# A change to a kernel

A Trainium2 kernel in raw Bass. Each change is traced through the code before it is run; then its result is given, and at the end why.

## The inputs

From the reference program:

~~~python
kernel_name = 'mk_audio_tower_d1_tok_aud1d512_r4_b42581'
~~~

The reference program's inputs, by name, type and shape:

~~~text
x: float32 [32, 120000]
L0_attn_nu: float32 [128]
L0_attn_theta: float32 [128]
L0_attn_gamma_real: float32 [128]
L0_attn_gamma_imag: float32 [128]
L0_ffn_Wr: float32 [128, 8]
L0_ffn_W1: float32 [8, 128, 512]
L0_ffn_b1: float32 [8, 512]
L0_ffn_W2: float32 [8, 512, 128]
L0_ffn_b2: float32 [8, 128]
~~~

## The kernel

This version passes the check below. Parts that the changes do not touch are left out, as marked.

~~~python
from contextlib import ExitStack
import numpy as np
import concourse.bass as bass
from concourse import mybir
ALU = mybir.AluOpType
ACT = mybir.ActivationFunctionType
AX = mybir.AxisListType
F32 = mybir.dt.float32
F16 = mybir.dt.float16
I32 = mybir.dt.int32
U16 = mybir.dt.uint16
P = 128
D = 128
ROWS, SAMPLES = 32, 120000
FRAMES = SAMPLES // D + 1
TAIL = SAMPLES % D
CHUNKS = 8
L = 120
LAST = FRAMES - (CHUNKS - 1) * L
HB = ROWS // 2
COLS = HB * CHUNKS
PADDED = L * CHUNKS
EPS = 1e-5
E, F, CAP = 8, 512, 1024
FC = F // P
# ... lines 26 to 32 stand in the diff
ROUNDS = 8
# ... lines 34 to 40 stand in the diff
WEAVES = D // WOVEN
SHIFTS = 30
PIECE = 5
REACH = L - SHIFTS + P
LAG = L - 1 + P
DVE_TILES = 8
ACT_TILES = 4
ACT_MID, ACT_END = DVE_TILES + ACT_TILES // 2, DVE_TILES + ACT_TILES
ACT_GROUPS = 3
# ... lines 50 to 55 left out
def constants():
    k, t = np.arange(D)[:, None].astype(np.float64), np.arange(D)[None, :].astype(np.float64)
    scale = np.full((D, 1), np.sqrt(2.0 / D))
    scale[0, 0] = np.sqrt(1.0 / D)
    basis = (scale * np.cos(np.pi * (2.0 * t + 1.0) * k / (2.0 * D))).astype(np.float32)
    p = np.arange(P)
    times = np.concatenate([np.arange(L + 1), np.arange(L - 1, -1, -1)])
# ... lines 63 to 68 left out
    parts = {
        "basis_t": basis.T,
        "identity": np.eye(P),
        "times": np.tile(times, (P, 1)),
# ... lines 73 to 92 left out
class Steps:
    def __init__(self, eng):
        self.eng, self.n, self.base = eng, 0, 0
    def one(self):
        self.n += 1
        return 1
    def all(self):
        return self.base + self.n
    def loop(self, start, end, per, peel=False):
        at = self.n
        first = start
        if peel:
            yield start
            assert self.n == at + per, (self.n - at, per)
            first = start + 1
        with self.eng.Fori(first, end) as i:
            self.base, self.n = i * per + (at - start * per), 0
            yield i
            assert self.n == per, (self.n, per)
        self.base, self.n = 0, at + (end - start) * per
def turns(eng, start, end, peel=False):
    if peel:
        yield start
        start += 1
    with eng.Fori(start, end) as i:
        yield i
def due(value):
    return not isinstance(value, int) or value > 0
def build(nc, x, nu, theta, gamma_r, gamma_i, Wr, W1, b1, W2, b2, out):
    table, at = constants()
    const_dram = nc.inline_tensor(table, name="constants").ap()
    zeros_dram = nc.inline_tensor(np.zeros((HB, D - TAIL), np.float32), name="zeros").ap()
# ... lines 125 to 132 stand in the diff
        def sb(name, shape, dt=F32):
            return ctx.enter_context(nc.sbuf_tensor(name, shape, dt))
        const = sb("const", [P, NC1])
        cut = {n: const[:, a:b] for n, (a, b) in at.items() if b <= NC1}
        wr_c = sb("wr_c", [P, E])
        mu = sb("mu", [P, 3])
        state_w = sb("state_w", [L, D, 2])
        powers = sb("powers", [P, HB])
        hid_all = sb("hid", [P, COLS, D])
        hid = hid_all[0:L]
        xn_all = sb("xn", [P, D, COLS])
        xn = xn_all[0:L + 2]
# ... lines 145 to 148 left out
            "p (j w) -> p j w", w=WOVEN)
        xin_all = sb("xin", [P, 2, HB, D])
# ... lines 151 to 161 stand in the diff
        e2 = sb("e2", [P, 2, COLS])
        s2 = sb("s2", [P, 2, COLS])
        carry = sb("carry", [P, 2, HB])
# ... lines 165 to 174 left out
        def take(where, words):
            region, n = free[where]
            free[where][1] = n + words
            assert n + words <= region.shape[1], where
            return region[:, n:n + words]
# ... lines 180 to 186 stand in the diff
            "p (s f n) -> p s f n", s=2, f=FC)
        gone = take("xn", TB * L).rearrange("p (a b) -> p a b", b=L)
        normed_at = free["xn"][1]
# ... lines 190 to 196 stand in the diff
        keep = take("xin", TB * L // 2).bitcast(F16).rearrange("p (a b) -> p a b", b=L)
        rank = take("xn", TB * (L + 2) // 2).bitcast(F16).rearrange("p (a b) -> p a b", b=L + 2)
        slots = take("setup", CAP)
        slots16 = take("xin", CAP // 2).bitcast(F16)
        onehot = ring_all[:, :, :, :].rearrange("p a b c -> p (a b c)")[:, 0:2 * CAP].bitcast(F16).rearrange(
            "p (s a b) -> p s a b", s=2, a=2)
        in_front = take("xin", TB * (L + 2) // 2).bitcast(F16).rearrange("p (a b) -> p a b", b=L + 2)
# ... lines 204 to 214 left out
        limits = take("xin", TB).bitcast(F16).rearrange("p (a b) -> p a b", b=TB)
        scores, parts, weight = (take("setup", E * SLOT_TILES).rearrange("p (e m) -> p e m", m=SLOT_TILES)
                                 for _ in range(3))
        counts = sb("counts", [P, 4], F16)
        normed = xn_all[:, :, :].rearrange("p a b -> p (a b)")[
            :, normed_at:normed_at + 2 * SLOT_TILES * D].rearrange("p (s m d) -> p s m d", s=2, m=SLOT_TILES)
        marked = take("xin", 4 * L).rearrange("p (a b) -> p a b", b=L)
# ... lines 222 to 229 stand in the diff
            return 6 if q and e < E - 1 else 7
        def sem(name):
            return ctx.enter_context(nc.semaphore(name))
# ... lines 233 to 245 left out
        wr_ready = sem("wr_ready")
# ... lines 247 to 250 left out
        dve_own = sem("dve_own")
# ... lines 252 to 261 left out
        xn_pool = sem("xn_pool")
        e_ready = sem("e_ready")
        e_copied = sem("e_copied")
        s_ready = sem("s_ready")
        y_ready = sem("y_ready")
# ... lines 267 to 282 stand in the diff
        gone_in = sem("gone_in")
        sum_ready = sem("sum_ready")
# ... lines 285 to 319 left out
        e_moved = [sem(f"e_moved{group}") for group in range(3)]
# ... lines 321 to 327 stand in the diff
            return bass.AP(x.tensor, c * (L * D) + h * HB * SAMPLES, [[D, rows], [SAMPLES, HB], [1, D]])
        def out_rows(h, c, rows):
            return bass.AP(out.tensor, c * (L * D) + h * HB * FRAMES * D, [[D, rows], [FRAMES * D, HB], [1, D]])
        R_, ANG, RED, SIN, COS, Q = (setup[:, n, 0:NT] for n in range(6))
# ... lines 332 to 334 left out
        def _(sp):
# ... lines 336 to 338 left out
            sp.dma_start(wr_c[:, :], Wr).then_inc(wr_in, 16)
            step = ring_all[:, 0, 0, :].ap[0][0]
            def shifted_kernels(piece):
                first = piece * PIECE
# ... lines 343 to 347 left out
            def state_answers():
                sp.dma_start(bass.AP(answers.tensor, 0, [[P * WOVEN, WEAVES], [WEAVES * P * WOVEN, 2], [1, P * WOVEN]]),
                             bass.AP(woven.tensor, woven.offset + LAG * WOVEN,
                                     [[WOVEN * step, WEAVES], [P * WOVEN, 2], [1, P * WOVEN]])).then_inc(toeplitz_out, 16)
            def weights(e, slot):
                sp.dma_start(w1_ring[:, slot], bass.AP(W1.tensor, e * (D * F) + slot * D * F,
# ... lines 354 to 364 stand in the diff
                        if c >= 2:
# ... lines 366 to 407 left out
                def move_ends(g):
                    first, end = GROUPS[g]
                    sp.wait_ge(e_copied, 8 * h + end // 16)
                    for ri in range(2):
                        sp.dma_start(e2[first:end, ri, :],
                                     ends[ri:97 + ri:32, first // 16:end // 16]).then_inc(e_moved[g], 16)
                def move_states(g):
                    first, end = GROUPS[g]
                    sp.wait_ge(s_ready, 3 * h + g + 1)
                    for ri in range(2):
                        sp.dma_start(xn[L + ri:L + ri + 1, first:end, :], s2[first:end, ri, :]).then_inc(s_moved[g], 16)
# ... lines 419 to 432 left out
                else:
                    sp.dma_start(b2_all[:, :, :].rearrange("p e d -> p (e d)"),
                                 bass.AP(b2.tensor, 0, [[0, P], [1, E * D]])).then_inc(vectors_in, 16)
                    sp.dma_start(wr_all[:, :, :].rearrange("p d e -> p (d e)"),
                                 bass.AP(Wr.tensor, 0, [[0, P], [1, E * D]])).then_inc(vectors_in, 16)
                    sp.dma_start(b1_rows[:, :], b1.rearrange("e (f p) -> (e f) p", p=P)).then_inc(vectors_in, 16)
# ... lines 439 to 477 stand in the diff
                             ).then_inc(gone_in, 16)
# ... lines 479 to 482 left out
            with sp.Fori(1, E // 2) as i:
# ... lines 484 to 487 left out
        def _(act):
# ... lines 489 to 492 left out
            act.activation(R_, cut["times"], ACT.Exp, scale=par[:, 5:6]).then_inc(decay_ready, 1)
# ... lines 494 to 497 left out
            for h in range(2):
                def copy_xt(n, G):
                    act.wait_ge(xt_ready, G + 1)
                    if due(G - 1):
                        act.wait_ge(h_ready, G - 1)
                    act.activation(xt[:, n % 2], banks[:, n % 2, 0:4 * L].rearrange("p (a b) -> p a b", a=4),
                                   ACT.Copy).then_inc(xt_copied, 1)
                def copy_h(n, slot, G, cc):
                    act.wait_ge(h_ready, G + 1)
                    act.activation(hid[:, bass.ds(cc * (2 * HB) + (HB * slot + 4 * n), 4), :],
                                   banks[0:L, 2 + n % 4, :].rearrange("p (a b) -> p a b", a=4),
                                   ACT.Copy).then_inc(h_copied, 1)
                def normalise(c, slot, first, last):
                    if first == DVE_TILES:
                        act.wait_ge(nb_ready, c + (CHUNKS * h + 1))
                    for b in range(first, last):
                        ins = act.activation(xn[0:L, :, bass.ds(c * HB + b, 1)].rearrange("p k a -> p (k a)"),
                                             hid[:, bass.ds(c * HB + b, 1), :].rearrange("p a k -> p (a k)"),
                                             ACT.Identity, bias=small[:, slot, 6, b:b + 1],
                                             scale=small[:, slot, 4, b:b + 1])
                    if last == ACT_END:
                        ins.then_inc(xn_act, 1)
                def chunk(cc, slot, first=False, last=False):
                    G0 = 8 * cc + (4 * slot + 32 * h)
                    for n in range(4):
                        if not (last and n == 3):
                            copy_xt(n + 1, G0 + (n + 1))
                        copy_h(n, slot, G0 + n, cc)
# ... lines 526 to 534 stand in the diff
                    act.wait_ge(woven_ready, 2)
                    for w in range(1, WOVEN):
                        act.wait_ge(shift_ready, w)
# ... lines 538 to 543 stand in the diff
                if h == 0:
                    for n in range(2):
                        act.wait_ge(turned_tables, n + 1)
                        act.activation(state_w[:, :, n], banks[0:L, 6 + n, 0:D], ACT.Copy).then_inc(state_w_ready, 1)
                chunk(CHUNKS // 2 - 1, 0)
                chunk(CHUNKS // 2 - 1, 1, last=True)
                normalise(CHUNKS - 1, 1, DVE_TILES, ACT_END)
                for r in range(8):
# ... lines 552 to 598 stand in the diff
                for i in turns(act, 0, ROUNDS // 2):
                    for k in range(2):
                        act.wait_ge(trials_ready, 2 * i + ((ROUNDS + 1) * phase + k + 1))
                        act.activation(marks_act, source, ACT.Sign, scale=-1.0, bias=trial[:, k, 2:3],
                                       accum_out=sc[:, 7:8]).then_inc(sign_ready, 1)
                        act.wait_ge(sign_ready, 2 * i + (ROUNDS * phase + k + 1))
                        act.activation(counts[:, 2:3], sc[:, 7:8], ACT.Identity, scale=0.5, bias=sc[:, 6:7]
# ... lines 606 to 608 left out
            act.activation(b1_cols[:, :], banks[:, 2, 0:E * FC], ACT.Copy).then_inc(b1_ready, 1)
# ... lines 610 to 617 left out
            for e in range(E):
                for g in range(2):
                    n = 2 * e + g
                    act.wait_ge(ft_ready, n + 1)
                    act.activation(xt_all[:, g], banks[:, 0, :], ACT.Copy).then_inc(ft_copied, 1)
# ... lines 623 to 631 left out
        def _(pe):
            pe.wait_ge(const_in, 16)
            pe.wait_ge(wr_in, 16)
            pe.matmul(banks[:, 2, 0:E], cut["ones"], wr_c[:, :], start=True, stop=True).then_inc(wr_sum, 1)
            pe.wait_ge(wr_ready, 1)
            for h in range(2):
                def turn(n, G, cc, x1):
# ... lines 639 to 642 left out
                    if due(G - 1):
                        pe.wait_ge(xt_copied, G - 1)
                    for i in range(4):
                        mm = pe.transpose(banks[:, n % 2, i * L:(i + 1) * L], xin[:, n // 4, 4 * (n % 4) + i, :],
                                          cut["identity"][0:L, 0:L])
                    mm.then_inc(xt_ready, 1)
                def dct(n, G):
                    pe.wait_ge(xt_copied, G + 1)
                    if due(G - 3):
                        pe.wait_ge(h_copied, G - 3)
                    for i in range(4):
                        mm = pe.matmul(banks[0:L, 2 + n % 4, i * D:(i + 1) * D], xt[:, n % 2, i, :],
                                       cut["basis_t"], start=True, stop=True)
                    mm.then_inc(h_ready, 1)
# ... lines 657 to 678 left out
                if h == 0:
                    pe.wait_ge(tables_ready, 2)
                    pe.wait_ge(woven_ready, WOVEN + 1)
                    for n, src in enumerate((ANG, RED)):
                        pe.transpose(banks[0:L, 6 + n, 0:D], src[:, L + 1:NT],
                                     cut["identity"]).then_inc(turned_tables, 1)
                eight(CHUNKS // 2 - 1, 112 * h + 112)
                pe.wait_ge(state_w_ready, 2)
                pe.wait_ge(xn_dve, CHUNKS * (h + 1) - 1)
# ... lines 688 to 694 stand in the diff
                    first, end = next(group for group in GROUPS if 16 * r < group[1])
                    for i in range(4):
                        for j in range(4):
                            k = first + (end - first) // 4 * j + 4 * (r - first // 16) + i
                            mm = pe.matmul(banks[32 * j:32 * j + 2, 6 + r % 2, i * COLS:(i + 1) * COLS - HB],
                                           state_w[:, k, :], xn[0:L, k, 0:COLS - HB], start=True, stop=True)
                    mm.then_inc(e_ready, 1)
                def products(i):
                    for n in range(8):
# ... lines 704 to 706 left out
                        if due(8 * i + (n + 32 * h - 3)):
                            pe.wait_ge(y_added, 8 * i + (n + 32 * h - 3))
                        for q in range(4):
                            mm = pe.matmul(banks[0:L, 2 + n % 4, q * COLS:(q + 1) * COLS],
# ... lines 711 to 713 left out
                        mm.then_inc(y_ready, 1)
                pe.wait_ge(xn_dve, CHUNKS * (h + 1))
                pe.wait_ge(xn_act, CHUNKS * (h + 1))
                pe.wait_ge(xn_pool, CHUNKS * (h + 1))
                for i in range(D // TURN):
                    pe.wait_ge(s_moved[min(i, 2)], 32 * (h + 1))
# ... lines 720 to 771 stand in the diff
            pe.wait_ge(vectors_in, 64)
            pe.transpose(banks[:, 2, 0:E * FC], b1_rows[:, :],
                         cut["identity"][0:E * FC, 0:E * FC]).then_inc(b1_turned, 1)
            pe.wait_ge(sum_ready, 1)
            pe.matmul(banks[:, 3, 0:1], cut["group"], sc[:, 4:5], start=True, stop=True).then_inc(sum_spread, 1)
            for phase in range(2):
                for i in turns(pe, 0, ROUNDS):
# ... lines 779 to 790 left out
            pe.matmul(banks[:, 6, 16:32], cut["ones"], tot[:, 0, :], start=False, stop=True).then_inc(offsets_ready, 1)
            def ranks(e, q):
# ... lines 793 to 798 left out
                for m in range(4):
                    for half in range(2):
                        mm = pe.matmul(banks[:, rank_bank(e, q), m * (L + 2):(m + 1) * (L + 2)],
# ... lines 802 to 804 left out
            def ffn_turn(n):
                if n < 2 * E:
# ... lines 807 to 809 left out
                    for m in range(4):
                        mm = pe.transpose(banks[:, 0, m * P:(m + 1) * P], normed[:, n // 2 % 2, 4 * (n % 2) + m, :],
# ... lines 812 to 820 left out
            for n in range(2 * E + 1):
# ... lines 822 to 835 left out
                if n:
# ... lines 837 to 842 left out
                    for m in range(4):
                        for f in range(FC):
                            mm = pe.matmul(banks[:, 5 + g, m * D:(m + 1) * D], acts[:, g, f, m * P:(m + 1) * P],
                                           w2_ring[:, e % 2, f, :], start=f == 0, stop=f == FC - 1)
                    mm.then_inc(down_ready, 1)
        @block.vector
        def _(dve):
            own = Steps(dve)
            dve.memset(banks[0:98, 6:8, :], 0.0)
            dve.memset(s2[:, :, 0:HB], 0.0)
# ... lines 853 to 858 stand in the diff
            dve.wait_ge(const_in, 16)
            dve.tensor_scalar(ANG, cut["times"], par[:, 1:2], None, ALU.mult).then_inc(dve_own, own.one())
            for n, (dst, quarter) in enumerate(((RED, 0.0), (ANG, 0.25))):
# ... lines 862 to 865 left out
                src = ANG
                for part in (C1, C2, C3):
                    dve.wait_ge(dve_own, own.all())
                    dve.scalar_tensor_tensor(dst, Q, -part, src, ALU.mult, ALU.add).then_inc(dve_own, own.one())
                    src = dst
                if n:
                    dve.wait_ge(dve_own, own.all())
                    dve.tensor_scalar(dst, dst, float(np.pi / 2), None, ALU.add).then_inc(dve_own, own.one())
                dve.wait_ge(dve_own, own.all())
                dve.tensor_scalar(dst, dst, PI_IN, -PI_IN, ALU.min, ALU.max).then_inc(reduced_ready, 1)
# ... lines 876 to 909 left out
            def moments(slot, ready, between=lambda step: None):
# ... lines 911 to 913 left out
                diff, total, var, mean_sum, _, mean = (small[:, slot, n, :] for n in range(6))
# ... lines 915 to 927 left out
            for h in range(2):
# ... lines 929 to 940 left out
                def front(cc, slot, first=False):
                    c = 2 * cc + slot
                    it = c + CHUNKS * h
# ... lines 944 to 969 left out
                def states(g):
                    part = slice(*GROUPS[g])
# ... lines 972 to 980 left out
                    for c in range(2, CHUNKS):
# ... lines 982 to 986 left out
                        for ri in range(2):
                            m = (2, 0)[ri]
                            dve.scalar_tensor_tensor(state(ri, c), state(1, c - 1), mu[part, m:m + 1],
                                                     carry[part, ri, :], ALU.mult, ALU.add).then_inc(dve_own, own.one())
                    dve.wait_ge(dve_own, own.all())
                    dve.nop().then_inc(s_ready, 1)
                def add_products(i):
                    for n in range(8):
                        dve.wait_ge(y_ready, 8 * i + (n + 32 * h + 1))
                        rows = hid[:, :, bass.ds(i * TURN + 4 * n, 4)]
                        dve.tensor_tensor(rows, rows, banks[0:L, 2 + n % 4, :].rearrange("p (k n) -> p n k", k=4),
                                          ALU.add).then_inc(y_added, 1)
# ... lines 999 to 1004 left out
                dve.wait_ge(y_added, 32 * (h + 1))
                def rows_moments(cc, slot):
                    c = 2 * cc + slot
                    it = c + CHUNKS * h
                    for n in range(4):
                        halves_stats(c, slot, n)
# ... lines 1011 to 1023 stand in the diff
            dve.memset(keep[:, :, 0:1], 0.0).then_inc(dve_own, own.one())
            for n, name in enumerate(("base_high", "base_low")):
                dve.tensor_copy(rank[:, :, L + n:L + n + 1].rearrange("p (h e) a -> p h (e a)", h=2),
                                cut[name].unsqueeze(2).broadcast_to([P, 2, E])).then_inc(dve_own, own.one())
# ... lines 1028 to 1037 stand in the diff
            dve.wait_ge(peak_turned, 1)
            dve.tensor_copy(mrow[:, :], banks[0:1, 0, 0:P]).then_inc(peak_row, 1)
            dve.wait_ge(peak_spread, 1)
            dve.tensor_tensor(mall, banks[:, 1, 0:P], cut["group"], ALU.mult).then_inc(dve_own, own.one())
            dve.wait_ge(dve_own, own.all())
            dve.tensor_tensor(mall, mall, cut["other_group"], ALU.add).then_inc(dve_own, own.one())
# ... lines 1044 to 1046 left out
            dve.tensor_scalar(far, far, -1.0, sc[:, 1:2], ALU.mult, ALU.add).then_inc(far_ready, 1)
            prefix, delta, wanted_below = trial[:, 0, 3:4], sc[:, 3:4], sc[:, 9:10]
            dve.memset(sc[:, 6:7], SEG / 2.0).then_inc(dve_own, own.one())
# ... lines 1050 to 1053 left out
            for phase, source in enumerate((upper, lower)):
                dve.tensor_copy(trial[:, 0, :], cut["trials"][:, 0:4]).then_inc(trials_ready, 1)
# ... lines 1056 to 1118 left out
            for half in range(2):
                part = slice(half * E, (half + 1) * E)
# ... lines 1121 to 1159 left out
            def choose(e):
                for q in range(2):
                    dve.wait_ge(row_ready, 2 * e + q + 1)
                    rows = banks[:, rank_bank(e, q), 0:4 * (L + 2)].rearrange("p (m t) -> p m t", m=4)
# ... lines 1164 to 1178 left out
            def prepare(e):
# ... lines 1180 to 1186 left out
                diff, total, half_var, mean_sum, rstd, mean, shift = (
# ... lines 1188 to 1223 left out
            def collect(e):
                for g in range(2):
                    dve.wait_ge(down_ready, 2 * e + g + 1)
                    dve.tensor_tensor(adds[:, e * SLOT_TILES + 4 * g:e * SLOT_TILES + 4 * g + 4, :],
                                      banks[:, 5 + g, :].rearrange("p (m d) -> p m d", m=4),
                                      b2_all[:, e:e + 1, :].broadcast_to([P, 4, D]), ALU.add).then_inc(down_copied, 1)
            def weigh(e, g):
                if g == 0:
                    dve.wait_ge(weight_ready, e + 1)
                    dve.tensor_tensor(weight[:, e, :], parts[:, e, :],
                                      spread[:, 3, e:e + 1].broadcast_to([P, SLOT_TILES]), ALU.mult).then_inc(dve_own, own.one())
                    dve.wait_ge(dve_own, own.all())
                dve.wait_ge(down_copied, 2 * e + g + 1)
                dst = adds[:, e * SLOT_TILES + 4 * g:e * SLOT_TILES + 4 * g + 4, :]
# ... lines 1238 to 1256 left out
        def _(pool):
            pool.memset(natural[:, :], float(np.e)).then_inc(powers_ready, 1)
            pool.memset(powers[:, :], -0.5).then_inc(powers_ready, 1)
# ... lines 1260 to 1266 stand in the diff
                        pool.wait_ge(var_ready, it + 1)
                        pool.tensor_tensor(small[:, slot, 4, :], small[:, slot, 2, :], powers[0:L, :],
                                           ALU.pow).then_inc(rstd_ready, 1)
                        pool.wait_ge(rstd_ready, it + 1)
# ... lines 1271 to 1290 stand in the diff
            rows = out.rearrange("b f d -> (b f) d")
            def find(e):
                if e > 1:
                    pool.wait_ge(found_in[e % 2], 128 * (e // 2))
                for m in range(SLOT_TILES):
                    pool.wait_ge(index_ready, 2 * e + m // 4 + 1)
                    n = e * SLOT_TILES + m
# ... lines 1298 to 1304 left out
            def add(e):
                if e:
                    pool.wait_ge(added, 128 * e)
                for m in range(SLOT_TILES):
                    pool.wait_ge(adds_ready, 2 * e + m // 4 + 1)
                    n = e * SLOT_TILES + m
                    pool.indirect_dma_start(rows, bass.IndirectOffsetOnAxis(ap=index[:, n:n + 1], axis=0),
                                            adds[:, n, :], None, compute_op=ALU.add, oob_is_err=True,
                                            bounds_check=ROWS * FRAMES - 1).then_inc(added, 16)
# ... lines 1314 to 1320 stand in the diff
            find(E - 1)
# ... lines 1322 to 1346 left out
~~~

## The check

Each version is built for the chip and then run in the instruction-level simulator with its race detector on. The run must end, and the outputs must be finite and agree with the reference within bounds. A version can fail by a data race, a semaphore race, a deadlock, NaN or inf, wrong values, a read of memory that it has not written, or a refusal by the build. The simulator fills memory that was never written with NaN and refuses most reads of bytes that still belong to an earlier tile. The race detector takes semaphore waits and drains, with what follows from them, as order. Queue order serves between TensorE's matmuls and transposes, except in the row-tile case below; on another engine it does not order a compute instruction's write after an earlier compute instruction's read, whatever the distance. It also counts as data races, when nothing orders them, two engines on one PSUM bank and 32-partition quadrant, reads included; two matmuls from different row tiles of one tiling mode into one bank and quadrant; and two Pool instructions in which different Q7 cores both read or both write the same 16 partitions, the cores being counted from each operand's start partition. A wait on an engine's compute instruction covers its earlier compute instructions. Most reads of SBUF or PSUM bytes last written under another tensor's name are refused, padding included.

## Change 1, to the kernel above

~~~diff
--- before.py
+++ after.py
@@ -26,7 +26,6 @@
 GROUPS = ((0, 32), (32, 64), (64, 128))
 SEGS = P // E
 SEG = ROWS * PADDED // SEGS
-ROWS_SEG = ROWS // SEGS
 FAR = 1e38
 PACK = 4096.0
 PACK_ROUND = 1.5 * 2.0**23 * PACK
@@ -34,7 +33,6 @@
 SLOT_TILES = CAP // P
 RANKED_FIRST = 6
 PREPARED_FIRST = 3
-ROWS_FIRST = 3
 RING, SLOTS = 8, 4
 TURN = RING * SLOTS
 WOVEN = 2
@@ -125,8 +123,6 @@
     toeplitz = nc.dram_tensor("toeplitz", [SHIFTS, WEAVES, REACH * WOVEN], F32).ap()
     answers = nc.dram_tensor("answers", [2, WEAVES, P * WOVEN], F32).ap()
     away_dram = nc.dram_tensor("away", [E, ROWS * PADDED], F32).ap()
-    scales_dram = nc.dram_tensor("scales", [ROWS * PADDED], F32).ap()
-    logits_dram = nc.dram_tensor("logits", [E, ROWS * PADDED], F32).ap()
     NC1 = at["slots_row"][0]
     NT = 2 * L + 1
     with ExitStack() as ctx:
@@ -151,11 +147,12 @@
         xin = xin_all[0:L]
         xt_all = sb("xt", [P, 2, 4 * D])
         xt = xt_all[:, :, 0:4 * L].rearrange("p s (a b) -> p s a b", a=4)
-        staged = sb("staged", [L, 3, 4, D])
+        centre = sb("centre", [L, HB - ACT_END, D])
+        wr_place = sb("wr_place", [P, 4, 4, E])
+        far = sb("far", [P, SEG])[:, :]
+        wide = sb("wide", [L, 2, HB, E])
         stats = sb("stats", [L, 2, HB, 6])
         small = sb("small", [L, 2, 7, HB])
-        lstage = sb("lstage", [P, 2, 4 * L])
-        scales = cut["times"][0:HB, 0:2 * L].rearrange("p (s t) -> p s t", s=2)
         setup = sb("setup", [P, 6, L + P])
         par = sb("par", [P, 6])
         ends = xin_all[:, :, :, :].rearrange("p a b c -> p (a b c)").rearrange("p (r i n) -> p r i n", r=D // 16, i=4)
@@ -180,7 +177,7 @@
         TB = 2 * E
         found = take("hid", E * SLOT_TILES * D).rearrange("p (a b) -> p a b", b=D)
         adds = take("hid", E * SLOT_TILES * D).rearrange("p (a b) -> p a b", b=D)
-        far = take("xn", SEG)
+        take("xn", SEG)
         seen = take("xn", SEG)
         take("xn", 2 * FC * 512 - 2 * SEG)
         acts = xn_all[:, :, :].rearrange("p a b -> p (a b)")[:, 0:2 * FC * 512].rearrange(
@@ -190,7 +187,7 @@
         work = [take("xn", TB * L) for _ in range(4)]
         upper, lower = (work[0].bitcast(U16)[:, n * SEG:(n + 1) * SEG] for n in range(2))
         marks = [seen.bitcast(U16)[:, n * SEG:(n + 1) * SEG] for n in range(2)]
-        far_scale, marks_act = work[1][:, 0:SEG], work[1].bitcast(U16)[:, 0:SEG]
+        marks_act = work[1].bitcast(U16)[:, 0:SEG]
         exps = work[2][:, 0:SEG]
         below, equal, n_below, n_equal = (
             room.bitcast(F16)[:, 0:TB * L].rearrange("p (a b) -> p a b", b=L) for room in work)
@@ -222,8 +219,8 @@
         place = sb("place", [P, 3, 4])
         base2 = sb("base2", [P, 4, 2])
         index = sb("index", [P, E * SLOT_TILES], I32)
-        fstats = sb("fstats", [P, SLOT_TILES, 6])
-        fsmall = sb("fsmall", [P, 3, 7, SLOT_TILES])
+        fstats = take("xn", SLOT_TILES * 6).rearrange("p (m n) -> p m n", m=SLOT_TILES)
+        fsmall = take("xn", 3 * 7 * SLOT_TILES).rearrange("p (s n m) -> p s n m", s=3, n=7)
         natural = sb("natural", [P, SLOT_TILES])
         banks = ctx.enter_context(nc.psum_tensor("banks", [P, 8, 512], F32))
         def rank_bank(e, q):
@@ -267,16 +264,15 @@
         y_added = sem("y_added")
         var2_ready = sem("var2_ready")
         rstd2_ready = sem("rstd2_ready")
-        staged_act = sem("staged_act")
-        staged_pool = sem("staged_pool")
         t2_ready = sem("t2_ready")
         l_part = sem("l_part")
         t2_copied = sem("t2_copied")
         scales_turned = sem("scales_turned")
-        l_copied = sem("l_copied")
-        rows_out = sem("rows_out")
+        placed = sem("placed")
+        far_copied = sem("far_copied")
+        wide_ready = sem("wide_ready")
+        raw_copied = sem("raw_copied")
         vectors_in = sem("vectors_in")
-        logits_in = sem("logits_in")
         far_ready = sem("far_ready")
         lower_ready = sem("lower_ready")
         far_out = sem("far_out")
@@ -321,7 +317,7 @@
         s_moved = [sem(f"s_moved{group}") for group in range(3)]
         x_in = [sem(f"x_in{slot}") for slot in range(2)]
         ring_in = [sem(f"ring_in{slot}") for slot in range(SLOTS)]
-        l_out = [sem(f"l_out{slot}") for slot in range(2)]
+        rows_out = [sem(f"rows_out{part}") for part in range(2)]
         weights_in = [sem(f"weights_in{slot}") for slot in range(2)]
         found_in = [sem(f"found_in{slot}") for slot in range(2)]
         def frames(h, c, rows):
@@ -354,11 +350,6 @@
                                                        [[F, D], [1, F]])).then_inc(weights_in[slot], 16)
                 sp.dma_start(w2_ring[:, slot], bass.AP(W2.tensor, e * (D * F) + slot * D * F,
                                                        [[D, P], [P * D, FC], [1, D]])).then_inc(weights_in[slot], 16)
-            def load_logits(half):
-                for dst, src, step in ((far_scale, scales_dram, 0), (far, logits_dram, ROWS * PADDED)):
-                    sp.dma_start(dst[half * P // 2:(half + 1) * P // 2, :],
-                                 bass.AP(src.tensor, half * (SEGS // 2) * SEG, [[SEG, SEGS // 2], [step, E], [1, SEG]])
-                                 ).then_inc(logits_in, 16)
             for h in range(2):
                 if h == 0:
                     for c in range(CHUNKS - 2):
@@ -439,39 +430,17 @@
                     sp.dma_start(slots, const_dram[:, NC1:NC1 + CAP]).then_inc(vectors_in, 16)
                     for slot in range(2):
                         weights(0, slot)
-                    sp.wait_ge(l_out[0], 80 * CHUNKS // 2)
-                    sp.wait_ge(l_out[1], 80 * CHUNKS // 2)
-                    sp.wait_ge(y_ready, 64)
-                    load_logits(0)
-                def store_logits(c, slot):
-                    for j in range(4):
-                        sp.dma_start(
-                            bass.AP(logits_dram.tensor, c * L + (h * HB + 4 * j) * PADDED,
-                                    [[ROWS * PADDED, E], [PADDED, 4], [1, L]]),
-                            lstage[32 * j:32 * j + E, slot, :].rearrange("p (b t) -> p b t", b=4),
-                        ).then_inc(l_out[slot], 16)
-                    sp.dma_start(bass.AP(scales_dram.tensor, c * L + h * HB * PADDED, [[PADDED, HB], [1, L]]),
-                                 scales[:, slot, :]).then_inc(l_out[slot], 16)
                 sp.wait_ge(y_added, 32 * (h + 1))
                 def store_rows(c):
                     rows = LAST if c == CHUNKS - 1 else L
-                    sp.dma_start(out_rows(h, c, rows), hid[0:rows, HB * c:HB * (c + 1), :]).then_inc(rows_out, 16)
-                for c in range(ROWS_FIRST):
+                    sp.dma_start(out_rows(h, c, rows), hid[0:rows, HB * c:HB * (c + 1), :]).then_inc(rows_out[c // 4], 16)
+                for c in range(CHUNKS):
                     store_rows(c)
-                for c in range(CHUNKS):
-                    sp.wait_ge(l_copied, c + (CHUNKS * h + 1))
-                    store_logits(c, c % 2)
-                    if c + ROWS_FIRST < CHUNKS:
-                        store_rows(c + ROWS_FIRST)
-            sp.wait_ge(rows_out, 16 * 16)
-            sp.wait_ge(l_out[0], 80 * 8)
-            sp.wait_ge(l_out[1], 80 * 8)
-            sp.wait_ge(y_ready, 64)
-            load_logits(1)
             sp.wait_ge(far_ready, 1)
-            sp.dma_start(bass.AP(away_dram.tensor, 0, [[SEG, SEGS], [ROWS * PADDED, E], [1, SEG]]),
-                         far).then_inc(far_out, 16)
-            sp.wait_ge(far_out, 16)
+            for h in range(2):
+                sp.dma_start(bass.AP(away_dram.tensor, h * HB * PADDED, [[PADDED, HB], [ROWS * PADDED, E], [1, PADDED]]),
+                             far[:, h * PADDED:(h + 1) * PADDED]).then_inc(far_out, 16)
+            sp.wait_ge(far_out, 32)
             for half in range(2):
                 sp.dma_start(gone[:, half * E:(half + 1) * E, :],
                              bass.AP(away_dram.tensor, half * P * L, [[L, P], [ROWS * PADDED, E], [1, L]])
@@ -526,9 +495,11 @@
                         if n >= 2 and not first:
                             normalise(2 * cc + (slot - 1), 1 - slot, *((DVE_TILES, ACT_MID), (ACT_MID, ACT_END))[n - 2])
                 if h:
-                    act.wait_ge(rows_out, 16 * CHUNKS)
                     act.wait_ge(l_part, 4 * CHUNKS)
                 copy_xt(0, 32 * h)
+                if h:
+                    act.wait_ge(rows_out[0], 64)
+                    act.wait_ge(scales_turned, CHUNKS)
                 chunk(0, 0, first=True)
                 chunk(0, 1, last=h == 0)
                 if h == 0:
@@ -538,6 +509,8 @@
                         act.activation(woven[0:P - w, :, w], banks[0:P - w, 6 + w % 2, 0:LAG + 2 * P],
                                        ACT.Copy).then_inc(woven_ready, 1)
                     copy_xt(0, 8)
+                if h:
+                    act.wait_ge(rows_out[1], 64)
                 for cc in turns(act, 1, CHUNKS // 2 - 1):
                     for slot in range(2):
                         chunk(cc, slot)
@@ -552,47 +525,32 @@
                     act.wait_ge(e_ready, 8 * h + r + 1)
                     act.activation(ends[0:98, r], banks[0:98, 6 + r % 2, :].rearrange("p (a b) -> p a b", a=4),
                                    ACT.Copy).then_inc(e_copied, 1)
-                def stage(c, n):
-                    it = c + CHUNKS * h
-                    before = (4 * it - 1, 4 * it - 2, 4 * it + 1)[n]
-                    if due(before):
-                        act.wait_ge(t2_ready, before)
-                    act.activation(staged[:, n % 2], hid[:, bass.ds(c * HB + 4 * n, 4), :],
-                                   ACT.Copy).then_inc(staged_act, 1)
-                def logits_out(c, slot, stored):
-                    it = c + CHUNKS * h
+                def widen(cc, slot):
+                    it = 2 * cc + (slot + CHUNKS * h)
+                    act.wait_ge(rstd2_ready, it + 1)
+                    if due(it - 1):
+                        act.wait_ge(scales_turned, it - 1)
+                    act.activation(wide[:, slot], small[:, slot, 4, :].unsqueeze(2).broadcast_to([L, HB, E]),
+                                   ACT.Copy).then_inc(wide_ready, 1)
                     act.wait_ge(l_part, 4 * it + 4)
-                    if due(stored):
-                        act.wait_ge(l_out[slot], stored)
-                    act.activation(lstage[0:104, slot, :], banks[0:104, 4 + slot, 0:4 * L], ACT.Copy)
-                    act.wait_ge(scales_turned, it + 1)
-                    act.activation(scales[:, slot, :], banks[0:HB, 6 + slot, 0:L], ACT.Copy).then_inc(l_copied, 1)
-                def turned(cc, slot, stored=None, last=False):
-                    c = 2 * cc + slot
+                    act.activation(far[:, bass.ds(cc * (2 * L) + (slot * L + h * PADDED), L)],
+                                   banks[:, 6 + slot, 0:L], ACT.Copy).then_inc(raw_copied, 1)
+                def turned(cc, slot, first=False):
                     for n in range(4):
-                        if n < ACT_GROUPS - 1:
-                            stage(c, n + 1)
-                        elif n == 3 and not last:
-                            stage(c + 1, 0)
-                        G = 4 * c + (n + 32 * h)
+                        G = 8 * cc + (4 * slot + n + 32 * h)
                         act.wait_ge(t2_ready, G + 1)
                         if due(G - 1):
                             act.wait_ge(l_part, G - 1)
                         act.activation(xt[:, n % 2], banks[:, n % 2, 0:4 * L].rearrange("p (a b) -> p a b", a=4),
                                        ACT.Copy).then_inc(t2_copied, 1)
-                        if n == 1 and stored is not None:
-                            logits_out(c - 1, 1 - slot, stored)
-                act.wait_ge(y_added, 32 * (h + 1))
-                stage(0, 0)
-                turned(0, 0)
-                turned(0, 1, 320 * h)
-                with act.Fori(1, CHUNKS // 2 - 1) as cc:
-                    turned(cc, 0, 80 * cc + (320 * h - 80))
-                    turned(cc, 1, 80 * cc + 320 * h)
-                cc = CHUNKS // 2 - 1
-                turned(cc, 0, 80 * cc + (320 * h - 80))
-                turned(cc, 1, 80 * cc + 320 * h, last=True)
-                logits_out(2 * cc + 1, 1, 80 * cc + 320 * h)
+                        if n == 1 and not first:
+                            widen(cc + (slot - 1), 1 - slot)
+                turned(0, 0, first=True)
+                turned(0, 1)
+                for cc in turns(act, 1, CHUNKS // 2):
+                    turned(cc, 0)
+                    turned(cc, 1)
+                widen(CHUNKS // 2 - 1, 1)
             act.wait_ge(far_ready, 1)
             act.activation(exps, far, ACT.Exp, scale=-1.0, accum_out=sc[:, 4:5]).then_inc(sum_ready, 1)
             for phase, source in enumerate((upper, lower)):
@@ -688,7 +646,7 @@
                 pe.wait_ge(xn_act, CHUNKS * (h + 1) - 1)
                 pe.wait_ge(xn_pool, CHUNKS * (h + 1) - 1)
                 if due(CHUNKS * h):
-                    pe.wait_ge(l_copied, CHUNKS * h)
+                    pe.wait_ge(far_copied, CHUNKS * h)
                 for r in range(8):
                     if due(8 * h + r - 1):
                         pe.wait_ge(e_copied, 8 * h + r - 1)
@@ -720,52 +678,43 @@
                     products(i)
                 def turn2(n, c):
                     it = c + CHUNKS * h
-                    if n < ACT_GROUPS:
-                        pe.wait_ge(staged_act, it * ACT_GROUPS + (n + 1))
-                    else:
-                        pe.wait_ge(staged_pool, it * (4 - ACT_GROUPS) + (n - ACT_GROUPS + 1))
                     if due(4 * it + (n - 1)):
                         pe.wait_ge(t2_copied, 4 * it + (n - 1))
-                    for i in range(4):
-                        mm = pe.transpose(banks[:, n % 2, i * L:(i + 1) * L], staged[:, 2 if n == 3 else n % 2, i, :],
+                    for j in range(4):
+                        mm = pe.transpose(banks[:, n % 2, j * L:(j + 1) * L], hid[:, c * HB + 4 * j + n, :],
                                           cut["identity"][0:L, 0:L])
                     mm.then_inc(t2_ready, 1)
-                def logits(n, c, slot):
+                def logits(n, c):
                     it = c + CHUNKS * h
                     pe.wait_ge(t2_copied, 4 * it + (n + 1))
                     if n == 0 and due(it - 1):
-                        pe.wait_ge(l_copied, it - 1)
-                    pe.matmul(banks[32 * n:32 * n + E, 4 + slot, 0:4 * L], wr_c[:, :], xt_all[:, n % 2, 0:4 * L],
-                              start=True, stop=True).then_inc(l_part, 1)
-                def turn_scales(c, slot):
+                        pe.wait_ge(far_copied, it - 1)
+                    for j in range(4):
+                        mm = pe.matmul(banks[32 * j:32 * (j + 1), 6 + c % 2, 0:L],
+                                       wr_place[:, n, :, :].rearrange("p a b -> p (a b)"), xt[:, n % 2, j, :],
+                                       start=n == 0, stop=n == 3)
+                    mm.then_inc(l_part, 1)
+                def turn_scales(c):
                     it = c + CHUNKS * h
-                    pe.wait_ge(rstd2_ready, it + 1)
+                    pe.wait_ge(wide_ready, it + 1)
                     if due(it - 1):
-                        pe.wait_ge(l_copied, it - 1)
-                    pe.transpose(banks[0:HB, 6 + slot, 0:L], small[:, slot, 4, :], cut["identity"][0:L, 0:L]
-                                 ).then_inc(scales_turned, 1)
-                def rows_chunk(cc, slot, first=False, last=False):
-                    c = 2 * cc + slot
+                        pe.wait_ge(far_copied, it - 1)
+                    pe.transpose(banks[:, 6 + c % 2, 2 * P:2 * P + L],
+                                 wide[:, c % 2, :, :].rearrange("p b e -> p (b e)"),
+                                 cut["identity"][0:L, 0:L]).then_inc(scales_turned, 1)
+                pe.wait_ge(y_added, 32 * (h + 1))
+                turn2(0, 0)
+                for c in range(CHUNKS):
                     for n in range(4):
                         if n < 3:
                             turn2(n + 1, c)
-                        elif not last:
+                        elif c + 1 < CHUNKS:
                             turn2(0, c + 1)
-                        if n == 0 and not first:
-                            turn_scales(c - 1, 1 - slot)
-                        logits(n, c, slot)
-                pe.wait_ge(y_added, 32 * (h + 1))
-                turn2(0, 0)
-                rows_chunk(0, 0, first=True)
-                rows_chunk(0, 1)
-                for cc in turns(pe, 1, CHUNKS // 2 - 1):
-                    rows_chunk(cc, 0)
-                    rows_chunk(cc, 1)
-                rows_chunk(CHUNKS // 2 - 1, 0)
-                rows_chunk(CHUNKS // 2 - 1, 1, last=True)
-                turn_scales(CHUNKS - 1, 1)
+                        logits(n, c)
+                        if n == 0 and c:
+                            turn_scales(c - 1)
+                turn_scales(CHUNKS - 1)
             pe.wait_ge(peak_ready, 1)
-            pe.wait_ge(l_copied, 16)
             pe.transpose(banks[0:1, 0, 0:P], sc[:, 0:1], cut["identity"]).then_inc(peak_turned, 1)
             pe.wait_ge(peak_row, 1)
             pe.matmul(banks[:, 1, 0:P], cut["ones"][0:1, :], mrow[:, :], start=True, stop=True).then_inc(peak_spread, 1)
@@ -853,6 +802,10 @@
             dve.wait_ge(wr_sum, 1)
             dve.scalar_tensor_tensor(wr_c[:, :], banks[:, 2, 0:E], -1.0 / D, wr_c[:, :],
                                      ALU.mult, ALU.add).then_inc(wr_ready, 1)
+            dve.memset(wr_place[:, :, :, :], 0.0).then_inc(wr_ready, 1)
+            dve.wait_ge(wr_ready, 2)
+            for n in range(4):
+                dve.tensor_copy(wr_place[:, n, n, :], wr_c[:, :]).then_inc(placed, 1)
             dve.wait_ge(params_in, 64)
             dve.wait_ge(a_ready, 1)
             dve.tensor_scalar(par[:, 5:6], par[:, 4:5], -1.0, None, ALU.mult).then_inc(rate_ready, 1)
@@ -1011,13 +964,21 @@
                     if due(it - 1):
                         dve.wait_ge(scales_turned, it - 1)
                     moments(slot, var2_ready)
+                def scaled(cc, slot):
+                    it = 2 * cc + (slot + CHUNKS * h)
+                    dve.wait_ge(scales_turned, it + 1)
+                    dve.wait_ge(raw_copied, it + 1)
+                    part = far[:, bass.ds(cc * (2 * L) + (slot * L + h * PADDED), L)]
+                    dve.tensor_tensor(part, part, banks[:, 6 + slot, 2 * P:2 * P + L], ALU.mult).then_inc(far_copied, 1)
                 rows_moments(0, 0)
                 rows_moments(0, 1)
-                for cc in own.loop(1, CHUNKS // 2 - 1, 14):
+                scaled(0, 0)
+                for cc in own.loop(1, CHUNKS // 2, 14):
                     rows_moments(cc, 0)
+                    scaled(cc - 1, 1)
                     rows_moments(cc, 1)
-                rows_moments(CHUNKS // 2 - 1, 0)
-                rows_moments(CHUNKS // 2 - 1, 1)
+                    scaled(cc, 0)
+                scaled(CHUNKS // 2 - 1, 1)
             dve.memset(keep[:, :, :], 1.0).then_inc(dve_own, own.one())
             dve.memset(in_front[0:1, 0:E, :], 0.0).then_inc(dve_own, own.one())
             dve.wait_ge(dve_own, own.all())
@@ -1028,10 +989,8 @@
             dve.wait_ge(vectors_in, 64)
             dve.tensor_copy(slots16, slots).then_inc(dve_own, own.one())
             dve.tensor_copy(group16, cut["group"]).then_inc(dve_own, own.one())
-            dve.wait_ge(logits_in, 64)
-            dve_far = far.rearrange("p (r n) -> p r n", r=ROWS_SEG)
-            dve.tensor_tensor(far, far, far_scale, ALU.mult).then_inc(dve_own, own.one())
-            dve.wait_ge(dve_own, own.all())
+            dve_far = far.rearrange("p (r n) -> p r n", r=2)
+            dve.wait_ge(far_copied, 2 * CHUNKS)
             dve.memset(dve_far[:, :, FRAMES:PADDED], -FAR).then_inc(dve_own, own.one())
             dve.wait_ge(dve_own, own.all())
             dve.tensor_reduce(sc[:, 0:1], far, AX.X, ALU.max).then_inc(peak_ready, 1)
@@ -1260,7 +1219,7 @@
             pool.wait_ge(powers_ready, 2)
             for h in range(2):
                 if h:
-                    pool.wait_ge(t2_ready, 4 * CHUNKS * h)
+                    pool.wait_ge(scales_turned, CHUNKS * h)
                 for cc in turns(pool, 0, CHUNKS // 2):
                     for slot in range(2):
                         it = 2 * cc + (slot + CHUNKS * h)
@@ -1271,20 +1230,14 @@
                         last_tiles = bass.ds(cc * (2 * HB) + (HB * slot + ACT_END), HB - ACT_END)
                         mean, scale = (small[:, slot, n, ACT_END:HB].unsqueeze(2).broadcast_to([L, HB - ACT_END, D])
                                        for n in (5, 4))
-                        pool.tensor_tensor(staged[:, 2, 0:HB - ACT_END], hid[:, last_tiles, :], mean,
+                        pool.tensor_tensor(centre[:, :, :], hid[:, last_tiles, :], mean,
                                            ALU.subtract).then_inc(centred, 1)
                         pool.wait_ge(centred, it + 1)
                         pool.tensor_tensor(xn[0:L, :, last_tiles].rearrange("p k b -> p b k"),
-                                           staged[:, 2, 0:HB - ACT_END], scale, ALU.mult).then_inc(xn_pool, 1)
-                pool.wait_ge(y_added, 32 * (h + 1))
-                for cc in turns(pool, 0, CHUNKS // 2, peel=h == 0):
+                                           centre[:, :, :], scale, ALU.mult).then_inc(xn_pool, 1)
+                for cc in turns(pool, 0, CHUNKS // 2):
                     for slot in range(2):
                         it = 2 * cc + (slot + CHUNKS * h)
-                        for n in range(ACT_GROUPS, 4):
-                            if due(4 * it + (n - 3)):
-                                pool.wait_ge(t2_ready, 4 * it + (n - 3))
-                            pool.tensor_copy(staged[:, 2], hid[:, bass.ds(cc * (2 * HB) + (HB * slot + 4 * n), 4), :]
-                                             ).then_inc(staged_pool, 1)
                         pool.wait_ge(var2_ready, it + 1)
                         pool.tensor_tensor(small[:, slot, 4, :], small[:, slot, 2, :], powers[0:L, :],
                                            ALU.pow).then_inc(rstd2_ready, 1)
@@ -1314,7 +1267,8 @@
             pool.wait_ge(far_ready, 1)
             pairs = far.bitcast(U16).rearrange("p (n a) -> p n a", a=2)
             pool.tensor_copy(lower, pairs[:, :, 0:1].rearrange("p n a -> p (n a)")).then_inc(lower_ready, 1)
-            pool.wait_ge(rows_out, 16 * 16)
+            for part in range(2):
+                pool.wait_ge(rows_out[part], 64 * 2)
             for e in range(E - 1):
                 find(e)
             numerators(0)
~~~

### Trace

1. Hunks in diff order.
- Constants ROWS_SEG and ROWS_FIRST, and DRAM tensors `scales` and `logits`, go.
- SBUF: `staged`, `lstage` and `scales` go; `centre`, `wr_place`, `far`, `wide` come. `fstats` and `fsmall` move into `xn`; `far_scale` goes.
- Semaphores: `placed`, `far_copied`, `wide_ready`, `raw_copied` come; `rows_out` becomes a pair; `staged_*`, `l_copied`, `logits_in`, `l_out` go.
- SP: the logits round trip goes; `far` goes to `away_dram` in two DMAs.
- ACT: `widen` replaces `stage` and `logits_out`; waits before the second half's hid writes change.
- PE: `turn2` reads hid with stride 4; `logits` accumulates into banks 6 and 7, columns 0:L; `turn_scales` writes the same banks, columns 256:376.
- DVE: `wr_place` setup; `scaled`; the peak now waits for `far_copied`.
- Pool: `centre` replaces staged[:, 2]; its waits change; both `rows_out` parts are awaited.

2. Space per partition. Removed: staged 6144, lstage 3840, fstats 192, fsmall 672, in all 10848 bytes. Added: centre 4·128·4 = 2048, wr_place 512, far 1920·4 = 7680, wide 1024, in all 11264. Growth is 416 bytes and the total cannot be formed from the printed lines. `take("xn", SEG)` keeps the old offset reserved, so `seen` does not move. `fstats` and `fsmall` add 48 + 168 words, guarded by the assertion in `take`; the other takes are partly left out.

3. Does the layout of `far` agree with its consumers? SEGS = 16, SEG = 1920 = 2·960. `turn2(n, c)` puts hid tile 4j+n at position j. `wr_place[:, n, n, :]` holds the weights, so the matmul into partitions 32j..32j+31 puts them at 32j + 8n + e = 8b + e with b = 4j + n, and zeros elsewhere. Four n accumulate, start at n = 0, stop at n = 3. `wide` is [L, HB, E], transposed to partition 8b + e. The `away_dram` pattern `[[PADDED, HB], [ROWS * PADDED, E], [1, PADDED]]` with offset h·HB·PADDED restores row 16h + b. The frame mask with r = 2 covers columns 938..959 of each half. The values agree.

4. Is `wr_place` ready for PE? The memset counts `wr_ready` to 2, DVE waits for 2, then makes four copies counting `placed`. No printed line waits on `placed`, but `pe.wait_ge(y_added, 32 * (h + 1))` waits on later DVE instructions and covers these copies. That closes it.

5. Does accumulation survive in the shared bank? For c = 0, logits(0..3, 0) fill bank 6, columns 0:120. The order on PE is then logits(0, 1) in bank 7, then turn_scales(0) in bank 6, columns 256:376. The group of chunk 0 has already ended at logits(3, 0), so clearing bits harms nothing: the Trainium skill's PSUM page says only bits are cleared, not data. logits(0, 2) next starts in bank 6 after `far_copied` ≥ 1, which is DVE's scaled(0). The sums hold.

6. Does anything else touch the bank while turn_scales writes it? For it = 0 the ACT order, from `turned(0, 1)` at n = 1, is `widen(0, 0)`:
- wait `rstd2_ready` ≥ 1, write `wide[:, 0]`, `wide_ready` becomes 1;
- `act.wait_ge(l_part, 4 * it + 4)`, that is 4;
- read `banks[:, 6 + slot, 0:L]`, bank 6, all partitions, then `raw_copied` becomes 1.
The PE order is logits(0, 1), then `pe.wait_ge(wide_ready, it + 1)`, that is 1, then the transpose into `banks[:, 6 + c % 2, 2 * P:2 * P + L]`, bank 6, all partitions. `far_copied` is not waited on, since it - 1 is not positive.

7. Is the ACT read ordered against that PE write? One direction would need PE to wait for `raw_copied`; only DVE's `scaled` waits on it. The `far_copied` wait reaches it - 1, so it covers chunk it - 2 and not this raw copy. The other direction would need ACT to wait for `scales_turned` ≥ it + 1 before the raw copy; the printed wait is `it - 1` and stands before `wide`. `l_part` ≥ 4 is met by logits(3, 0), issued before turn_scales(0), so it says nothing about the transpose.

Could the t2 chain order them? turn_scales(0) follows logits(0, 1), which needs `t2_copied` ≥ 5, from ACT's turned(0, 1) at n = 0. That precedes widen in ACT's queue, so it only bounds the past. The next t2 copy, n = 2, comes after the raw copy on ACT, but on PE logits(1, 1), the first to need more, comes after turn_scales(0) or needs only `t2_copied` ≥ 6, which comes before widen. Nothing ties the two accesses.

8. Same check at a middle trip, it = 5, bank 7: PE waits for `wide_ready` ≥ 6 and `far_copied` ≥ 4; ACT's raw read follows `wide` of 5 after `l_part` ≥ 24. Again both start off the same event, the end of `wide`. At the last, it = 15, turn_scales(7) of h = 1 and widen(3, 1) stand the same way. So every trip has it, with both accesses released at nearly the same moment. The columns are disjoint, 0:120 against 256:376, but the Trainium skill's PSUM page says a different address in the same bank and quadrant still collides.

9. DVE against both: `scaled` waits for `scales_turned` it + 1 and `raw_copied` it + 1, so its bank read and its in-place multiply on `far` come after both. The next user of the bank waits on `far_copied`. In h = 1, e-matmuls into banks 6 and 7 wait for `far_copied` ≥ 8. These close.

10. Slot reuse. `wide[:, slot]` is rewritten after `scales_turned` ≥ it - 1, covering the transpose of it - 2. Pool overwrites small[slot, 4] after `var2_ready`, whose DVE moments wait for `scales_turned` ≥ it - 1, which implies the earlier `wide` read. Pool enters h = 1 after `scales_turned` ≥ 8.

11. hid reuse in h = 1. ACT waits for `rows_out[0]` ≥ 64 and `scales_turned` ≥ 8 before chunk 0, and `rows_out[1]` ≥ 64 before chunk 2, cc = 1; tiles of chunks 4..7 are written from cc = 2. PE's turn2 reads precede turn_scales(7). Ordered. The final `rows_out` waits of 128 per part match 8 DMAs each.

12. Deadlock? DVE runs rm(0), rm(1), scaled(0), rm(2), scaled(1). scaled(0) needs turn_scales(0), which needs `wide` of 0, which needs `rstd2_ready` 1 from rm(0). PE's logits(0, 2) needs scaled(0). No cycle appears.

13. Weighing: layout, counts and reuse hold. The raw copy on ACT and the scale transpose on PE touch one bank and all four quadrants with no order in either direction, from the first chunk on every schedule. The forecast is a data race by PSUM bank conflict.

Verdict before the run: it fails with a data race (chance of passing: 7 in 100).

### Result

The version failed with a data race.

~~~text
PsumBankConflict: PSUM bank conflict (core 0): PE WRITE(banks) and the earlier Activation READ(banks) both use PSUM bank 6, partitions 0-31, and nothing orders them: the earlier instruction is Activation instruction #119 and engine PE is only synchronized with Activation instructions through #118.
Prior Instruction I-955 : ACT Activation wait:S[l_part]>=4 out=[dt.float32@far_set:[[1920, 128], [1, 120]]] in=[dt.float32@banks_set+3072:[[4096, 128], [1, 120]], 0, 1, 0] func=ActivationFunctionType.Copy  update:S[raw_copied]++1
Current Instruction I-2553 :  PE Matmult wait:S[wide_ready]>=1 out=[dt.float32@banks_set+3328:[[4096, 128], [1, 120]]] in=[dt.float32@const_set+128:[[1092, 120], [1, 120]], dt.float32@wide_set:[[256, 120], [1, 128]]] start_tensor_calc=True stop_tensor_calc=True is_transpose=True tile_size=(128, 128) tile_position=(0, 0)  update:S[scales_turned]++1
~~~

## Trying a fix

Steps 6 to 8 found this: I-2553, PE's scale transpose into bank 6, waits only for `wide_ready`, #118; I-955, the raw copy, is #119. PE must also wait for `raw_copied`. An ACT wait for the transpose instead would delay the copy behind PE's queue.

~~~diff
--- before.py
+++ after.py
@@ -698,4 +698,5 @@
                     it = c + CHUNKS * h
                     pe.wait_ge(wide_ready, it + 1)
+                    pe.wait_ge(raw_copied, it + 1)
                     if due(it - 1):
                         pe.wait_ge(far_copied, it - 1)
~~~

The raw copy of a chunk now ends before its transpose starts, in both halves and both banks. No cycle follows: the copy needs `l_part` 4 * it + 4, which PE counts before `turn_scales`, and the transpose of two chunks earlier. `raw_copied` rises on ACT alone, so its waits are sound. No space is added. What remains is a second fault hidden until now, likely in the reused `xn` space or left-out lines; passing is the likelier result. Chance of passing: 82 in 100.

The patched version passed the check.

The run confirms that `pe.wait_ge(raw_copied, it + 1)` removes the reported conflict, and no further fault shows; the patched version was not run on a chip. It cures the fault for every chunk and keeps the shared bank. Given up is the overlap of the raw copy with its own transpose, which the bank forbids anyway. The `wide_ready` wait above is now redundant. An ACT wait for `scales_turned` `it + 1` before the raw copy would also order the pair.

## Why change 1 failed

The deciding rule is the check's and the Trainium skill's PSUM page's: bank and quadrant count, not address. That page measured a TensorE write with a ScalarE read, at disjoint columns too, as an error with mostly wrong reads, so an overlap would be an error on a chip too. Before the change, logits went to `4 + slot` and scales to `6 + slot`, so the two never shared a bank.

The trace in hindsight. Steps 6 and 7 decided it and hold: they give the pair in the message and show that `far_copied`, `l_part` and the t2 chain leave it unordered. Step 8's recurrences follow from the code, but the message names only the first, so they were not seen in a run.

Step 2 left the space total open; the build got through, which settles it. Steps 3, 5, 11 and 12 agree with the pass of the patched version, which keeps those lines and the shared bank. Step 10 rests partly on `moments`, whose body is largely left out, though the `scales_turned` wait before it is printed.

To carry over. When a change brings two engines' accesses into one PSUM bank and quadrant, in whatever columns, check that waits order the two accesses themselves, in either direction. A wait for an earlier instruction on the other engine does not cover a later one.
